# A change to a kernel

A Trainium2 kernel in raw Bass. Each change is traced through the code before it is run; then its result is given, and at the end why.

## The kernel

This version passes the check below. Parts that the changes do not touch are left out, as marked.

~~~python
from contextlib import ExitStack
import concourse.bass as bass
from concourse import mybir
F32 = mybir.dt.float32
BF16 = mybir.dt.bfloat16
I32 = mybir.dt.int32
ALU = mybir.AluOpType
ACT = mybir.ActivationFunctionType
AX = mybir.AxisListType
P = 128
CT = 32
GT = 4
NG = CT // GT
HMAX = 4
# ... lines 15 to 19 left out
PARTS = 3
MG = 7
# ... lines 22 to 31 left out
def program(nc, x, src, dst, layers, ln_w, ln_b, out):
    N, F = x.shape
    E = src.shape[0]
    NB = ceil_div(N, P)
    OT = ceil_div(E, P)
    NC = ceil_div(OT + NB - 1, CT)
    NC += NC % 2
    NT = NC * CT
    TG = ceil_div(NT, P)
    NL = len(layers)
    HS = [lay["att"].shape[0] for lay in layers]
    FS = [h * F for h in HS]
    FP = [max(f, P) for f in FS]
    WR = [FP[l] + HMAX for l in range(NL)]
    WS = [FS[l] + 2 * HS[l] for l in range(NL)]
    KI = [F] + FS[:-1]
# ... lines 48 to 53 stand in the diff
    LASTN = N - (NB - 1) * P
    NPAD = (OT + 1) * P - E
    W_DMAS = [0]
    for l in range(NL):
        W_DMAS.append(W_DMAS[-1] + 16 * (2 * KC[l] + HS[l]))
    W_DMAS = W_DMAS[1:]
    V_DMAS = 16 * 3
    STARTS = [NB * q // MG for q in range(MG + 1)]
    group_of = [q for q in range(MG) for _ in range(STARTS[q], STARTS[q + 1])]
    with ExitStack() as ctx:
        def sb(name, shape, dt=F32):
            return ctx.enter_context(nc.sbuf_tensor(name, shape, dt))
        def sem(name):
            return ctx.enter_context(nc.semaphore(name))
# ... lines 68 to 74 left out
        table = [dram(f"table{l}", (NB * P, WR[l])) for l in range(NL)]
        ring = sb("ring", [P, 2 * CT * WROW])
        acc = sb("acc", [P, NB, WSUM])
        xr_parts = sb("xr_parts", [P, PARTS, NB, FMAX], BF16)
        s_self = sb("s_self", [P, NB, HMAX])
# ... lines 80 to 84 left out
        ones = sb("ones", [P, P])
# ... lines 86 to 90 left out
        pen_f = sb("pen_f", [P, NC, P], BF16)
        pen_b = sb("pen_b", [P, NC, P], BF16)
        chunk_cont = sb("chunk_cont", [1, NC])
        row_pen_f = sb("row_pen_f", [1, NC, CT], BF16)
        row_pen_b = sb("row_pen_b", [1, NC, CT], BF16)
        heads_pen_f = sb("heads_pen_f", [1, HMAX, CT + 1])
        heads_pen_b = sb("heads_pen_b", [1, HMAX, CT])
        carry_pen_f = sb("carry_pen_f", [1, NC, CT], BF16)
        carry_pen_b = sb("carry_pen_b", [1, NC, CT], BF16)
# ... lines 100 to 103 left out
        weighted = sb("weighted", [P, 2, GT, WSUM])
# ... lines 105 to 111 left out
        prob_e = sb("prob_e", [P, 2, CT, HMAX])
        max_e = sb("max_e", [P, 2, CT, HMAX])
        run_in = sb("run_in", [1, HMAX, CT + 1])
        run_row = sb("run_row", [1, HMAX, CT + 1])
        back_row = sb("back_row", [1, HMAX, CT])
        linear = sb("linear", [P, P])
        carry_b = sb("carry_b", [1, HMAX, CT])
        boundary = sb("boundary", [1, 2, HMAX])
        first_hot = sb("first_hot", [1, P])
        carry_col = sb("carry_col", [P, 2 + HMAX])
        rescale = sb("rescale", [P, HMAX])
        bias_out = sb("bias_out", [P, FMAX])
        att_hi = sb("att_hi", [P, FMAX])
        att_lo = sb("att_lo", [P, FMAX])
        att_cols = sb("att_cols", [P, 2, 2 * CT - HMAX])
        node_mask = sb("node_mask", [P, NB])
# ... lines 128 to 133 stand in the diff
        ps_s = ctx.enter_context(nc.psum_tensor("ps_s", [P, 512], F32))
        ps_m = ctx.enter_context(nc.psum_tensor("ps_m", [P, 512], F32))
        ps_o = ctx.enter_context(nc.psum_tensor("ps_o", [P, 2, 512], F32))
        assert 2 * AREA + 4 * FMAX + 8 * NB * HMAX <= 2 * CT * WROW
        spare = ring[:, 2 * AREA:]
        weights = spare[:, 0:4 * FMAX].rearrange("p (k f) -> p k f", k=2)
        small = spare[:, 4 * FMAX:4 * FMAX + 8 * NB * HMAX].rearrange("p (k n) -> p k n", k=8)
        tmp = relu_z[:, :, :, :, :].rearrange("p a t k e -> p (a t k e)").rearrange("p (k f) -> p k f", f=FMAX)
        assert AREA + 4 * FMAX <= CT * WR[0] and max(WR) == WR[0] and (NC - 1) % 2 == 1
        bias_in, bias_rest = (ring[0:PARTS, AREA + k * 2 * FMAX:AREA + (k + 1) * 2 * FMAX] for k in range(2))
        PM_L, PM_F, PM_C, PM_B = P, 2 * P, 3 * P, 3 * P + 2
        PM_PROB, PM_MAX = PM_L, PM_F
# ... lines 146 to 163 left out
        x_in = sem("x_in")
        att_room = sem("att_room")
        vectors_in = sem("vectors_in")
        weights_in = sem("weights_in")
        att_ready = sem("att_ready")
        bias_ready = sem("bias_ready")
        h_ready = sem("h_ready")
        turned = sem("turned")
        turned_out = sem("turned_out")
# ... lines 173 to 186 stand in the diff
        merge_exp = sem("merge_exp")
        merge_weights = sem("merge_weights")
        self_ready = sem("self_ready")
        stat_ready = sem("stat_ready")
        stat_sum = sem("stat_sum")
        x_again_room = sem("x_again_room")
        root_go = sem("root_go")
        root_done = sem("root_done")
        result_ready = sem("result_ready")
# ... lines 196 to 213 left out
        block = ctx.enter_context(nc.Block())
        tile_of, copies = score[0:CT, :], run_bwd[0:CT, 0:P // 2].bitcast(BF16)
        back_in = shifted[0:1, :].rearrange("o (h t) -> o h t", h=HMAX)
        att_new = att_cols[:, :, CT - HMAX:CT]
        def area(which, width):
            o = which * AREA
            return ring[:, o:o + NB * width].rearrange("p (b f) -> p b f", b=NB)
        def turned_in(l):
            return ring[:, AREA:AREA + KC[l] * NB * P].rearrange("p (k n) -> p k n", k=KC[l])
# ... lines 223 to 228 stand in the diff
            v = ring[:, o:o + n]
            return v if dt == F32 else v.bitcast(dt)
        TP = TG * P
        dst_l, dst_f, junk = prep(0, EROW, I32), prep(EROW, EROW), prep(2 * EROW, EROW)
        PR = 3 * EROW
        dst_r, src_r = prep(PR, TP, I32), prep(PR + TP, TP, I32)
        loc_w, valid, key_w, src_w = (prep(PR + k * TP, TP) for k in (2, 3, 4, 5))
        loc_bf = ring[:, PR + 6 * TP:PR + 6 * TP + TP // 2].bitcast(BF16)
# ... lines 237 to 246 left out
        key_t = [ring[:, k * NC * P:(k + 1) * NC * P].rearrange("p (c e) -> p c e", c=NC) for k in range(3)]
        o = 3 * NC * P
# ... lines 249 to 251 left out
        pen_parts = [(pen, c0, min(4, NC - c0)) for pen in (pen_f, pen_b) for c0 in range(0, NC, 4)]
        def rows(l, x2, t, n):
            s = (x2 * CT + t) * WR[l]
            return ring[:, s:s + n * WR[l]].rearrange("p (t w) -> p t w", t=n)
# ... lines 256 to 261 left out
        def edge_phase(eng, l, run):
            b = l * NC
            for c, scores, softmax, old, new in ((b, True, False, False, False), (b + 1, True, True, False, True)):
                run((None, c), scores, softmax, slots((None, c), old, new))
            for k in range(2, NC):
                run((None, b + k), True, True, slots((None, b + k), True, True))
            for c, scores, softmax, old, new in ((b + NC, False, True, True, True), (b + NC + 1, False, False, True, False)):
# ... lines 269 to 278 left out
        def local(l, c, a, b):
            return lin(shift(c, -l * NC), a, b)
        def at_least(eng, s, value):
            if not isinstance(value, int) or value > 0:
                eng.wait_ge(s, value)
# ... lines 284 to 286 left out
        def _(sp):
# ... lines 288 to 321 left out
            def load_vectors(l):
                lay = layers[l]
                for q, name in enumerate(("bl", "br")):
                    sp.dma_start(bias_in[:, q * FS[l]:(q + 1) * FS[l]], broadcast(lay[name], PARTS)).then_inc(vectors_in, 16)
                sp.dma_start(att_hi[:, 0:FS[l]], broadcast(lay["att"].rearrange("h f -> (h f)"))).then_inc(vectors_in, 16)
            def load_weights(l):
                lay = layers[l]
                if l > 0:
                    sp.wait_ge(prepared, l * NC * NG)
                for q, name in enumerate(("Wl", "Wr")):
                    for k in range(KC[l]):
                        sp.dma_start(weights[0:KP[l], k, q * FS[l]:(q + 1) * FS[l]],
                                     lay[name][k * P:k * P + KP[l], :]).then_inc(weights_in, 16)
                with nc.allow_non_contiguous_dma(reason="a column of attention weights"):
                    for h in range(HS[l]):
                        a = h * F % P
                        sp.dma_start(att_new[a:a + F, h * F // P, h:h + 1],
                                     lay["att"][h, :].rearrange("(f o) -> f o", o=1)).then_inc(weights_in, 16)
            def local_destinations(l, c, j):
                at_least(sp, oht_ready, lin(c, NG // 2, j - 1))
                sp.dma_start(locbc[:, j % 2, :],
                             loc_d[bass.ds(local(l, c, CT, j * 2 * GT), 2 * GT), :]
                             .rearrange("t e -> (t e)").rearrange("(o f) -> o f", o=1).partition_broadcast(P)[:, 0, :]
                             ).then_inc(loc_in[j % 2], 16)
            sp.wait_ge(att_room, 1)
            load_vectors(0)
            for l in range(NL):
# ... lines 349 to 355 stand in the diff
                if l == 0:
                    local_destinations(0, (None, 0), 0)
                for c in range(2):
                    for j in range(1, NG // 2 + 1):
                        local_destinations(l, (None, l * NC + c), j)
                for k in range(2, NC):
                    for j in range(1, NG // 2 + 1):
                        local_destinations(l, (None, l * NC + k), j)
                sp.wait_ge(prepared, (l + 1) * NC * NG - NG)
                if l < NL - 1:
                    load_vectors(l + 1)
                sp.dma_start(area(0, WR[l]), table[l].rearrange("(b p) f -> p b f", p=P)).then_inc(table_again, 16)
# ... lines 368 to 373 left out
            sp.dma_start(out[0:(NB - 1) * P, :].rearrange("(b p) f -> p b f", p=P),
                         area(1, F)[:, 0:NB - 1, :]).then_inc(result_out, 16)
            sp.dma_start(out[(NB - 1) * P:N, :], area(1, F)[0:LASTN, NB - 1, :]).then_inc(result_out, 16)
            sp.wait_ge(result_out, 32)
        @block.gpsimd
        def _(pool):
            n = [0]
            def link(ins):
                n[0] += 1
                ins.then_inc(pool_own, 1)
                pool.wait_ge(pool_own, n[0])
# ... lines 385 to 391 left out
            pool.iota(tile_of.rearrange("t (k g h) -> t k g h", k=GT, g=NG), pattern=[[1, GT], [GT, NG], [0, HMAX]],
                      base=0, channel_multiplier=0, allow_small_or_imprecise_dtypes=True)
            pool.memset(ones[:, :], 1.0)
            pool.memset(ones_rows[:, :], 1.0)
# ... lines 396 to 408 left out
            def gather(l, c, first):
# ... lines 410 to 412 left out
                for g in range(NG):
                    at_least(pool, prepared, lin(c, NG, g + 1 - 2 * NG))
# ... lines 415 to 420 left out
            def node_phase(l):
                fs = FS[l]
                pool.wait_ge(vectors_in, V_DMAS * (l + 1))
                pool.tensor_scalar(att_lo[:, 0:fs], att_hi[:, 0:fs], SLOPE_ATT, None, ALU.mult)
                link(pool.tensor_copy(bias_part[:, 0, 0:2 * fs], bias_in[:, 0:2 * fs]))
                pool.tensor_scalar(att_hi[:, 0:fs], att_hi[:, 0:fs], 1.0 - SLOPE_ATT, None, ALU.mult)
                link(pool.tensor_tensor(bias_rest[:, 0:2 * fs], bias_in[:, 0:2 * fs], bias_part[:, 0, 0:2 * fs], ALU.subtract))
                link(pool.tensor_copy(bias_part[:, 1, 0:2 * fs], bias_rest[:, 0:2 * fs]))
                link(pool.tensor_tensor(bias_rest[:, 0:2 * fs], bias_rest[:, 0:2 * fs], bias_part[:, 1, 0:2 * fs], ALU.subtract))
                pool.tensor_scalar(bias_rest[:, 0:2 * fs], bias_rest[:, 0:2 * fs], ident[0:PARTS, 2:3], None, ALU.mult)
                link(pool.tensor_scalar(bias_part[:, 0, 0:2 * fs], bias_part[:, 0, 0:2 * fs], ident[0:PARTS, 0:1], None, ALU.mult))
# ... lines 432 to 473 stand in the diff
                    gather(l, (None, l * NC + k), False)
            for q in range(MG):
                merge(NL - 1, q)
        @block.scalar
        def _(act):
            def relu(l, c, g):
                v = lin(c, NG, g)
                act.wait_ge(z_ready, lin(c, NG, g + 1))
                at_least(act, scored, lin(c, NG, g - 1))
                nk = FP[l] // P
                act.activation(relu_z[:, g % 2, :, 0:nk, :],
                               ps_z[:, g % 2, :, :].rearrange("p a b -> p (a b)")[:, 0:GT * nk * P]
                               .rearrange("p (t k e) -> p t k e", t=GT, k=nk), ACT.Relu).then_inc(relu_ready, 1)
            def linear_part(l, c):
                act.activation(linear[:, :].rearrange("p (k g h) -> p k g h", k=GT, g=NG),
                               rows(l, par(c), 0, CT)[:, :, FP[l]:FP[l] + HMAX].rearrange("p (g k) h -> p k g h", k=GT),
                               ACT.Copy).then_inc(linear_ready, 1)
# ... lines 491 to 494 left out
            def per_edge(l, c):
                act.wait_ge(sm_p, lin(c, SP_, 3))
                for d, o in ((prob_e, PM_PROB), (max_e, PM_MAX)):
                    act.activation(d[:, par(c), :, :].rearrange("p (g k) h -> p k g h", k=GT),
                                   ps_m[:, o:o + P].rearrange("p (k g h) -> p k g h", k=GT, g=NG),
                                   ACT.Copy).then_inc(sm_a, 1)
            def row_penalties(l, c):
                at_least(act, sm_v, lin(c, SV, 8 - SV))
                for d, v in ((heads_pen_f[:, :, 1:CT + 1], row_pen_f), (heads_pen_b[:, :, :], row_pen_b)):
                    ins = act.activation(d, v[:, bass.ds(local(l, c, 1, 0), 1), :].broadcast_to([1, HMAX, CT]), ACT.Copy)
                ins.then_inc(row_pen, 1)
            def weight_columns(l, c, g):
                h = HS[l]
                w = weighted[:, g % 2, :, :]
                act.wait_ge(sm_a, lin(c, SA, 4))
                at_least(act, summed, lin(c, CT, GT * (g - 1)))
                t = slice(g * GT, (g + 1) * GT)
                act.activation(w[:, :, 0:h * (F + 1)].rearrange("p t (h f) -> p t h f", h=h)[:, :, :, F],
                               prob_e[:, par(c), t, 0:h], ACT.Copy)
                act.activation(w[:, :, h * (F + 1):h * (F + 2)], max_e[:, par(c), t, 0:h],
                               ACT.Copy).then_inc(columns, 1)
# ... lines 516 to 531 left out
            def pen_copies():
                for j, (pen, c0, n) in enumerate(pen_parts):
                    act.wait_ge(pens_copied, j + 1)
                    act.activation(pen[:, c0:c0 + n, :], ps_z[:, j // 2 % 2, j % 2, 0:n * P].rearrange("p (c e) -> p c e", c=n),
                                   ACT.Copy).then_inc(pens_ready, 1)
            act.wait_ge(lists_ready, 1)
            for l in range(NL):
                for b in range(NB + 2):
                    if b < NB:
                        act.wait_ge(turned, l * NB + b + 1)
                        act.activation(turned_in(l)[0:KP[l], :, b * P:(b + 1) * P],
                                       ps_z[0:KP[l], b % 4 // 2, b % 2, 0:KC[l] * P].rearrange("p (k n) -> p k n", k=KC[l]),
                                       ACT.Copy).then_inc(turned_out, 1)
# ... lines 545 to 554 stand in the diff
                act.wait_ge(merge_ready, l + 1)
                for k in (2, 3):
                    ins = act.activation(small[:, k, :], small[:, k, :], ACT.Exp)
                ins.then_inc(merge_exp, 1)
            for q, v in enumerate((tiny[:, 3:4], small[:, 2, 0:NB])):
                act.wait_ge(root_go, q + 1)
                act.activation(y_root(q), v, ACT.Sqrt).then_inc(root_done, 1)
        @block.tensor
        def _(pe):
            pe.wait_ge(const_ready, 2)
            pe.wait_ge(counts_ready, 1)
            pe.matmul(ps_m[:, 0:NB - 1], ones[0:EDIV, :], cnt[0:EDIV, :], start=True, stop=True).then_inc(counts_sum, 1)
            pe.wait_ge(keys_ready, 1)
            for g in range(TG):
                if g >= 2:
                    pe.wait_ge(taken, g - 1)
                for k, w in enumerate((loc_w, src_w)):
                    ins = pe.transpose(ps_o[:, g % 2, k * P:(k + 1) * P], w[:, g * P:(g + 1) * P], ident[:, :])
                ins.then_inc(prep_turned, 1)
            def z_tile(l, c, g, k, blk):
                x2, nk = par(c), FP[l] // P
                z = ps_z[:, g % 2, :, :].rearrange("p a b -> p (a b)")
# ... lines 577 to 585 left out
                for q in range(nk):
                    for r in range(PARTS):
                        ins = pe.matmul(zk[q], xr_parts[:, r, bass.ds(blk, 1), q * P:(q + 1) * P].rearrange("p b f -> p (b f)"),
                                        oht[:, g // 2 % 2, (g % 2 * GT + k) * P:(g % 2 * GT + k + 1) * P],
                                        start=False, stop=(r == PARTS - 1 and q == nk - 1))
                if k == GT - 1:
                    ins.then_inc(z_ready, 1)
            def scores_of_group(l, c, g):
                hh, nk = HS[l], FP[l] // P
                if g == 0 and not (c[0] is None and c[1] == l * NC):
                    pe.wait_ge(sm_v, lin(shift(c, -1), SV, 1))
                pe.wait_ge(relu_ready, lin(c, NG, g + 1))
                for q in range(nk):
                    for k in range(GT):
                        ins = pe.matmul(ps_s[k * CT:(k + 1) * CT, 0:P], att_cols[:, q, CT - HMAX * (g + 1):2 * CT - HMAX * (g + 1)],
                                        relu_z[:, g % 2, k, q, :], start=(g == 0 and q == 0), stop=False)
                if g == NG - 1:
                    pe.wait_ge(linear_ready, lin(c, 1, 1))
                    ins = pe.matmul(ps_s[:, 0:P], linear[:, :], ident[:, :], start=False, stop=True)
                ins.then_inc(scored, 1)
            def softmax(l, c, step):
                pe.wait_ge(sm_v, lin(c, SV, (3, 14, 20)[step]))
                if step == 0:
                    at_least(pe, sm_a, lin(c, SA, 0))
                    pe.transpose(ps_m[0:1, PM_L:PM_L + P], run_fwd[:, P - 1:P], ident[:, :])
                    ins = pe.transpose(ps_m[0:1, PM_F:PM_F + P], run_bwd[:, 0:1], ident[:, :])
                elif step == 1:
                    for q, v in enumerate((run_fwd[0:1, :], run_bwd[0:1, :])):
                        pe.matmul(ps_m[:, PM_C + q:PM_C + q + 1], v,
                                  ones[0:1, 0:1], start=True, stop=True)
                    ins = pe.matmul(ps_m[:, PM_B:PM_B + HMAX], first_hot[:, :], boundary[:, 1, :], start=True, stop=True)
                else:
                    pe.wait_ge(sm_a, lin(c, SA, 1))
                    pe.transpose(ps_m[:, PM_PROB:PM_PROB + P], prob_t[:, :], ident[:, :])
                    ins = pe.transpose(ps_m[:, PM_MAX:PM_MAX + P], max_last[:, :], ident[:, :])
                ins.then_inc(sm_p, 1)
            def sum_tile(l, c, g, k):
# ... lines 623 to 625 left out
                at_least(pe, flushed, lin(c, CT, g * GT + k - 1))
                pe.matmul(ps_o[:, k % 2, 0:WS[l]], oh[:, g % 2, k, :], weighted[:, g % 2, k, 0:WS[l]],
                          start=True, stop=True).then_inc(summed, 1)
            def run_chunk(l):
                def run(c, scores, soft, plan):
                    for g, _, sums, _ in plan:
# ... lines 632 to 634 left out
                        for k in range(GT):
                            if scores:
                                z_tile(l, c, g, k, blks[k])
                            if sums:
                                sum_tile(l, *sums, k)
# ... lines 640 to 643 left out
                return run
            def total(q):
                pe.wait_ge(stat_ready, q + 1)
                pe.matmul(ps_m[:, q:q + 1], ones[:, :], tiny[:, q:q + 1], start=True, stop=True).then_inc(stat_sum, 1)
            for l in range(NL):
                if l == 0:
                    pe.wait_ge(x_in, 32)
                pe.wait_ge(att_ready, l + 1)
                for b in range(NB + 1):
# ... lines 653 to 659 stand in the diff
                        ins.then_inc(turned, 1)
                    if b == 0:
                        pe.wait_ge(taken, TG)
                        continue
# ... lines 664 to 686 stand in the diff
        @block.vector
        def _(dve):
            n = [0]
            def link(ins):
                n[0] += 1
                ins.then_inc(dve_own, 1)
                dve.wait_ge(dve_own, n[0])
            dve.memset(acc[:, :, :], 0.0)
# ... lines 695 to 702 left out
            dve.sem_inc(h_ready, MG)
            dve.wait_ge(dst_in, 16)
            link(dve.tensor_copy(dst_f[0:EDIV, :], dst_l[0:EDIV, :]))
            for b in range(1, NB):
                link(dve.tensor_scalar(junk[0:EDIV, :], dst_f[0:EDIV, :], float(b * P), None, ALU.is_lt))
                link(dve.tensor_reduce(cnt[0:EDIV, b - 1:b], junk[0:EDIV, :], AX.X, ALU.add))
# ... lines 709 to 716 left out
            link(dve.tensor_tensor_scan(cmod, cdelta, czero, 0.0, ALU.add, ALU.add))
            link(dve.tensor_tensor(cfloor, cfloor, cmod, ALU.add))
# ... lines 719 to 722 left out
            def wide(v):
                return v.unsqueeze(1).broadcast_to([P, TG, NB - 1])
            link(dve.tensor_tensor(ge3, tile_no[:, :].unsqueeze(2).broadcast_to([P, TG, NB - 1]), wide(cfloor), ALU.is_ge))
            link(dve.tensor_tensor(ged3, ge3, wide(cdelta), ALU.mult))
            link(dve.tensor_reduce(blk_f, ge3, AX.X, ALU.add))
            link(dve.tensor_reduce(run_f, ged3, AX.X, ALU.add))
            link(dve.tensor_tensor(run_f, tile_no[:, :], run_f, ALU.subtract))
# ... lines 730 to 735 left out
            link(dve.tensor_tensor(loc3, dst3, blk128.unsqueeze(2).broadcast_to([P, TG, P]), ALU.subtract))
# ... lines 737 to 739 left out
            link(dve.tensor_scalar(key_w, dst_r, 1.0, None, ALU.add))
            link(dve.tensor_tensor(key_w, key_w, valid, ALU.mult))
            link(dve.tensor_scalar(loc_w, loc_w, 1.0, None, ALU.add))
            link(dve.tensor_tensor(loc_w, loc_w, valid, ALU.mult))
            link(dve.tensor_scalar(loc_w, loc_w, -1.0, None, ALU.add))
# ... lines 745 to 759 left out
            def penalty(o, v):
                link(dve.tensor_scalar(o, v, -1.0, BIG, ALU.add, ALU.mult))
# ... lines 762 to 773 left out
            def node_phase(l):
                hh, fs = HS[l], FS[l]
                if l > 0:
                    merge_weights_of(l - 1)
                    merge(l - 1, 0)
                tab = area(0, WR[l])
                if FP[l] > fs:
                    dve.memset(xr_parts[:, :, :, fs:FP[l]], 0.0)
# ... lines 782 to 818 stand in the diff
                dve.tensor_scalar(oht[:, j % 2, :], locbc[:, j % 2, :], iota_col[:, 0:1], None,
                                  ALU.is_equal).then_inc(oht_ready, 1)
            def softmax(l, c, step):
                def done(k):
                    dve.wait_ge(sm_v, lin(c, SV, k))
                hh = HS[l]
                cl = local(l, c, 1, 0)
                def of_chunk(v):
# ... lines 827 to 835 left out
                if step == 0:
# ... lines 837 to 839 left out
                    dve.tensor_tensor_scan(run_fwd[:, :], flat(of_chunk(pen_f)), score[:, :], -BIG,
                                           ALU.add, ALU.max).then_inc(sm_v, 1)
                    dve.tensor_tensor_scan(run_bwd[:, ::-1], flat(of_chunk(pen_b)), score[:, ::-1],
                                           -BIG, ALU.add, ALU.max).then_inc(sm_v, 1)
                elif step == 1:
# ... lines 845 to 850 left out
                    dve.tensor_tensor_scan(run_row[:, :, :].rearrange("o h t -> o (h t)"),
                                           heads_pen_f[:, :, :].rearrange("o h t -> o (h t)"),
                                           run_in[:, :, :].rearrange("o h t -> o (h t)"), -BIG,
                                           ALU.add, ALU.max).then_inc(sm_v, 1)
                    done(6)
                    dve.tensor_tensor_scan(back_row[:, :, :].rearrange("o h t -> o (h t)")[:, ::-1],
                                           heads_pen_b[:, :, :].rearrange("o h t -> o (h t)")[:, ::-1],
                                           back_in[:, :, :].rearrange("o h t -> o (h t)")[:, ::-1], -BIG,
                                           ALU.add, ALU.max).then_inc(sm_v, 1)
                    done(7)
                    dve.tensor_tensor(placed(run_fwd), tiles(run_row, 0, CT),
                                      of_chunk(carry_pen_f).broadcast_to([1, HMAX, CT]).rearrange("o h (g k) -> o h g k", k=GT),
                                      ALU.add).then_inc(sm_v, 1)
                    done(8)
                    dve.tensor_tensor(carry_b[:, :, 0:CT - 1], back_row[:, :, 1:CT],
                                      of_chunk(carry_pen_b)[:, :, 0:CT - 1].broadcast_to([1, HMAX, CT - 1]),
                                      ALU.add).then_inc(sm_v, 1)
                    dve.tensor_tensor(boundary[:, 0, :], run_in[:, :, 0], back_row[:, :, 0],
                                      ALU.subtract).then_inc(sm_v, 1)
# ... lines 870 to 876 left out
                else:
                    dve.wait_ge(sm_p, lin(c, SP_, 2))
                    dve.tensor_copy(carry_col[:, :], ps_m[:, PM_C:PM_B + HMAX]).then_inc(sm_v, 1)
                    done(15)
                    dve.tensor_tensor_scan(run_fwd[:, :], flat(of_chunk(pen_f)), score[:, :], carry_col[:, 0:1],
                                           ALU.add, ALU.max).then_inc(sm_v, 1)
                    dve.tensor_tensor_scan(run_bwd[:, ::-1], flat(of_chunk(pen_b)), score[:, ::-1],
                                           carry_col[:, 1:2], ALU.add, ALU.max).then_inc(sm_v, 1)
# ... lines 885 to 887 left out
                    dve.tensor_tensor(shifted[:, :], score[:, :], edge_max[:, :], ALU.subtract).then_inc(sm_v, 1)
                    dve.scalar_tensor_tensor(out=max_last[:, ::-1], in0=flat(of_chunk(pen_b)), scalar=-1.0 / BIG,
                                             in1=edge_max[:, ::-1], op0=ALU.mult, op1=ALU.mult).then_inc(sm_v, 1)
            def one_hot(l, c, g):
                dve.tensor_tensor(oh[:, g % 2, :, :], iota_row[:, :].unsqueeze(1).broadcast_to([P, GT, P]),
                                  loc_e[:, bass.ds(local(l, c, CT, g * GT), GT)].unsqueeze(2).broadcast_to([P, GT, P]),
                                  ALU.is_equal)
            def weigh(l, c, g):
                hh = HS[l]
                dve.wait_ge(sm_a, lin(c, SA, 3))
                dve.tensor_tensor(weighted[:, g % 2, :, 0:hh * (F + 1)].rearrange("p t (h f) -> p t h f", h=hh)[:, :, :, 0:F],
                                  rows(l, par(c), g * GT, GT)[:, :, 0:FS[l]].rearrange("p t (h f) -> p t h f", h=hh),
                                  prob_e[:, par(c), g * GT:(g + 1) * GT, 0:hh].unsqueeze(3).broadcast_to([P, GT, hh, F]),
                                  ALU.mult).then_inc(prepared, 1)
            def flush(l, c, t, blk):
                hh = HS[l]
                if t == 0:
                    a = acc[:, bass.ds(blk, 1), 0:hh * (F + 1)].rearrange("p b (h f) -> p (b h) f", h=hh)
                    at_least(dve, flushed, lin(c, CT, 0))
                    dve.tensor_tensor(a, a, rescale[:, 0:hh].unsqueeze(2).broadcast_to([P, hh, F + 1]),
                                      ALU.mult).then_inc(rescaled, 1)
                    dve.wait_ge(rescaled, lin(c, 1, 1))
                a = acc[:, bass.ds(blk, 1), 0:WS[l]].rearrange("p b f -> p (b f)")
                at_least(dve, flushed, lin(c, CT, t))
                dve.wait_ge(summed, lin(c, CT, t + 1))
                dve.tensor_tensor(a, a, ps_o[:, t % 2, 0:WS[l]], ALU.add).then_inc(flushed, 1)
            def run_chunk(l):
                def run(c, scores, soft, plan):
                    for g, before, sums, ahead in plan:
                        if before and sums:
                            blks = blocks_of(dve, l, sums[0], sums[1] * GT - 1, GT)
                        elif sums:
                            blks = (None,) + blocks_of(dve, l, sums[0], sums[1] * GT, GT - 1)
                        elif before:
                            blks = blocks_of(dve, l, before[0], before[1] * GT + GT - 1, 1)
                        if scores and g == 0 and c[0] is None and c[1] == 0:
                            one_hot_t(l, c, 0)
                        if before:
# ... lines 926 to 932 stand in the diff
                        if ahead:
                            one_hot(l, *ahead)
                        if sums:
                            flush(l, sums[0], sums[1] * GT + 1, blks[2])
                        if ahead:
                            weigh(l, *ahead)
                        if sums:
                            flush(l, sums[0], sums[1] * GT + 2, blks[3])
                return run
            def merge_views(l):
                hh = HS[l]
                def v(k):
                    return small[:, k, :].rearrange("p (b h) -> p b h", b=NB)[:, :, 0:hh]
                return hh, FS[l], v, acc[:, :, 0:hh * (F + 1)].rearrange("p b (h f) -> p b h f", h=hh)
            def merge_weights_of(l):
                hh, fs, v, sums = merge_views(l)
                dve.wait_ge(flushed, (l + 1) * NT)
                l_acc, m_acc, self_ = sums[:, :, :, F], acc[:, :, hh * (F + 1):hh * (F + 2)], s_self[:, :, 0:hh]
                if l == 0 or hh < HMAX:
# ... lines 952 to 954 left out
                link(dve.tensor_tensor(v(0), v(0), m_acc, ALU.add))
                link(dve.tensor_tensor(v(1), v(0), self_, ALU.max))
                dve.tensor_tensor(v(2), v(0), v(1), ALU.subtract)
                link(dve.tensor_tensor(v(3), self_, v(1), ALU.subtract))
# ... lines 959 to 961 left out
                link(dve.tensor_tensor(v(4), v(4), v(3), ALU.add))
                link(dve.reciprocal(v(5), v(4)))
                dve.tensor_tensor(v(6), v(2), v(5), ALU.mult)
                link(dve.tensor_tensor(v(7), v(3), v(5), ALU.mult))
                dve.sem_inc(merge_weights, 1)
            def merge(l, q):
                hh, fs, v, sums = merge_views(l)
                b0, b1 = STARTS[q], STARTS[q + 1]
                x_sums = sums[:, b0:b1, :, 0:F]
# ... lines 971 to 982 stand in the diff
            link(dve.memset(att_cols[:, :, :], 0.0))
            dve.sem_inc(att_room, 1)
            for l in range(NL):
                node_phase(l)
                if l == 0:
                    dve.wait_ge(pens_ready, len(pen_parts))
                edge_phase(dve, l, run_chunk(l))
            merge_weights_of(NL - 1)
            for q in range(MG):
# ... lines 992 to 995 left out
            h, sq = area(1, F), area(0, F)
            def over_nodes(v):
                return v.unsqueeze(1).broadcast_to([P, NB, F])
            def over_features(v):
                return v.unsqueeze(2).broadcast_to([P, NB, F])
            def total(q, v):
                link(dve.tensor_reduce(small[:, 0, 0:NB], v, AX.X, ALU.add))
                link(dve.tensor_tensor(small[:, 0, 0:NB], small[:, 0, 0:NB], node_mask[:, :], ALU.mult))
                link(dve.tensor_reduce(tiny[:, q:q + 1], small[:, 0, 0:NB], AX.X, ALU.add))
                dve.sem_inc(stat_ready, 1)
                dve.wait_ge(stat_sum, q + 1)
                link(dve.tensor_scalar(tiny[:, 2 + q:3 + q], ps_m[:, q:q + 1], 1.0 / (N * F), None, ALU.mult))
            def inverse_root(y, v, t, q):
# ... lines 1009 to 1013 left out
                link(dve.tensor_scalar(t, t, -0.5, 1.5, ALU.mult, ALU.add))
                link(dve.tensor_tensor(y, y, t, ALU.mult))
            link(dve.tensor_tensor(h, h, x_place, ALU.add))
            total(0, h)
            link(dve.tensor_scalar(h, h, tiny[:, 2:3], None, ALU.subtract))
            link(dve.tensor_tensor(sq, h, h, ALU.mult))
            total(1, sq)
            link(dve.tensor_scalar(tiny[:, 3:4], tiny[:, 3:4], EPS, None, ALU.add))
# ... lines 1022 to 1024 left out
            link(dve.tensor_tensor(h, h, over_nodes(lnw[:, 1, :]), ALU.add))
            link(dve.tensor_tensor(h, h, x_place, ALU.add))
            mean, rstd, var = (small[:, k, 0:NB] for k in range(3))
            link(dve.tensor_reduce(mean, h, AX.X, ALU.add))
            link(dve.tensor_scalar(mean, mean, 1.0 / F, None, ALU.mult))
            link(dve.tensor_tensor(h, h, over_features(mean), ALU.subtract))
            link(dve.tensor_tensor(sq, h, h, ALU.mult))
            link(dve.tensor_reduce(rstd, sq, AX.X, ALU.add))
            link(dve.tensor_scalar(var, rstd, 1.0 / F, EPS, ALU.mult, ALU.add))
# ... lines 1034 to 1056 left out
~~~

## The check

Each version is built for the chip and then run in the instruction-level simulator with its race detector on. The run must end, and the outputs must be finite and agree with the reference within bounds. A version can fail by a data race, a semaphore race, a deadlock, NaN or inf, wrong values, a read of memory that it has not written, or a refusal by the build. The simulator fills memory that was never written with NaN and refuses most reads of bytes that still belong to an earlier tile.

## Change 1, to the kernel above

~~~diff
--- before.py
+++ after.py
@@ -48,6 +48,7 @@
     KC = [ceil_div(k, P) for k in KI]
     KP = [min(k, P) for k in KI]
     WROW, WSUM, FMAX = max(WR), max(WS), max(FS)
+    KC_MAX = max(KC)
     AREA = NB * WROW
     EDIV = max(d for d in range(1, P + 1) if E % d == 0)
     EROW = E // EDIV
@@ -128,6 +129,7 @@
         bias_part = sb("bias_part", [PARTS, 2, 2 * FMAX], BF16)
         bias_rows = sb("bias_rows", [PARTS, 2 * FMAX], BF16)
         ones_rows = sb("ones_rows", [PARTS, P], BF16)
+        q_cols = sb("q_cols", [P, 3, HMAX])
         lnw = sb("lnw", [P, 2, F])
         tiny = sb("tiny", [P, 8])
         ps_z = ctx.enter_context(nc.psum_tensor("ps_z", [P, 2, 2, 512], F32))
@@ -173,14 +175,16 @@
         projected = sem("projected")
         parted = sem("parted")
         second = sem("second")
-        q_ready = sem("q_ready")
+        q_product = sem("q_product")
+        q_weights = sem("q_weights")
         rest_ready = sem("rest_ready")
-        q_used = sem("q_used")
+        third = sem("third")
+        z_kept = sem("z_kept")
         taken = sem("taken")
         self_scored = sem("self_scored")
         self_summed = sem("self_summed")
         acc_clear = sem("acc_clear")
-        table_ready = sem("table_ready")
+        q_kept = sem("q_kept")
         table_out = sem("table_out")
         table_again = sem("table_again")
         merge_ready = sem("merge_ready")
@@ -223,6 +227,11 @@
         x_place = acc[:, :, 0:F]
         def layer_in(l, b, k):
             return x_place[:, b, :] if l == 0 else area(0, WR[l - 1])[:, b, k * P:k * P + KP[l]]
+        bias_q = bias_part[0:1, :, :].rearrange("p a b -> p (a b)").bitcast(F32)
+        def rest_of(b, n):
+            return tmp[:, 2 + b % 6, 0:n]
+        def q_place(b):
+            return ps_z[:, b % 4 // 2, b % 2, KC_MAX * P:KC_MAX * P + HMAX]
         def bank(b):
             return (ps_o[:, 0, :], ps_o[:, 1, :], ps_s[:, :], ps_m[:, :])[b % 4]
         def prep(o, n, dt=F32):
@@ -349,7 +358,7 @@
                 load_weights(l)
                 for q in range(MG):
                     b0, b1 = STARTS[q], STARTS[q + 1]
-                    sp.wait_ge(table_ready, l * MG + q + 1)
+                    sp.wait_ge(z_kept, l * NB + b1)
                     sp.dma_start(table[l][b0 * P:b1 * P, :].rearrange("(b p) f -> p b f", p=P),
                                  area(0, WR[l])[:, b0:b1, :]).then_inc(table_out, 16)
                 sp.dma_start(bias_out[:, 0:FS[l]], broadcast(layers[l]["bias"])).then_inc(bias_ready, 16)
@@ -432,42 +441,43 @@
                 link(pool.tensor_scalar(bias_part[:, 1, 0:2 * fs], bias_part[:, 1, 0:2 * fs], ident[0:PARTS, 1:2], None, ALU.mult))
                 link(pool.tensor_tensor(bias_part[:, 0, 0:2 * fs], bias_part[:, 0, 0:2 * fs], bias_part[:, 1, 0:2 * fs], ALU.add))
                 link(pool.tensor_tensor(bias_rows[:, 0:2 * fs], bias_part[:, 0, 0:2 * fs], bias_rest[:, 0:2 * fs], ALU.add))
+                link(pool.tensor_tensor(bias_q[:, 0:fs], bias_in[0:1, 0:fs], att_lo[0:1, 0:fs], ALU.mult))
                 pool.wait_ge(weights_in, W_DMAS[l])
                 hh = HS[l]
                 if hh < HMAX:
                     pool.memset(att_new[:, :, hh:HMAX], 0.0)
                 link(pool.tensor_scalar(att_new[:, :, 0:hh], att_new[:, :, 0:hh], 1.0 - SLOPE_ATT, None, ALU.mult))
                 pool.sem_inc(att_ready, 1)
+                for k in range(KC[l]):
+                    ins = pool.tensor_tensor(tmp[0:KP[l], k, 0:fs], weights[0:KP[l], k, 0:fs], att_lo[0:KP[l], 0:fs], ALU.mult)
+                ins.then_inc(q_product, 1)
                 if l > 0:
                     merge(l - 1, 0)
                 for b in range(NB):
                     if l > 0 and b == STARTS[group_of[b]] and group_of[b] + 1 < MG:
                         merge(l - 1, group_of[b] + 1)
-                    if b > 0 and b == STARTS[group_of[b]]:
-                        clear(l, group_of[b] - 1)
-                    pool.wait_ge(parted, l * NB + b + 1)
-                    if l * NB + b >= 2:
-                        pool.wait_ge(q_used, l * NB + b - 1)
-                    pool.tensor_tensor(tmp[:, 3 + b % 2, 0:fs], area(0, WR[l])[:, b, 0:fs], att_lo[:, 0:fs],
-                                       ALU.mult).then_inc(q_ready, 1)
-                clear(l, MG - 1)
-            def clear(l, q):
-                pool.wait_ge(turned, l * NB + STARTS[q + 1])
-                pool.memset(acc[:, STARTS[q]:STARTS[q + 1], :], 0.0).then_inc(acc_clear, 1)
+                    pool.wait_ge(second, l * NB + b + 1)
+                    pool.tensor_tensor(xr_parts[:, 2, b, 0:fs], rest_of(b, fs), xr_parts[:, 1, b, 0:fs],
+                                       ALU.subtract).then_inc(third, 1)
             def merge(l, q):
                 hh = HS[l]
                 if q == 0:
                     pool.wait_ge(table_again, 16 * (l + 1))
                     pool.wait_ge(merge_weights, l + 1)
+                    pool.wait_ge(bias_ready, 16 * (l + 1))
                 b0, b1 = STARTS[q], STARTS[q + 1]
-                xs = area(0, WR[l])[:, b0:b1, 0:FS[l]].rearrange("p b (h f) -> p b h f", h=hh)
+                y = area(0, WR[l])[:, b0:b1, 0:FS[l]]
+                xs = y.rearrange("p b (h f) -> p b h f", h=hh)
                 w = small[:, 7, :].rearrange("p (b h) -> p b h", b=NB)[:, b0:b1, 0:hh]
-                pool.tensor_tensor(xs, xs, w.unsqueeze(3).broadcast_to([P, b1 - b0, hh, F]), ALU.mult).then_inc(self_ready, 1)
+                link(pool.tensor_tensor(xs, xs, w.unsqueeze(3).broadcast_to([P, b1 - b0, hh, F]), ALU.mult))
+                pool.tensor_tensor(y, y, bias_out[:, 0:FS[l]].unsqueeze(1).broadcast_to([P, b1 - b0, FS[l]]),
+                                   ALU.add).then_inc(self_ready, 1)
             for l in range(NL):
                 if l == 0:
                     pool.wait_ge(lists_ready, 1)
                 node_phase(l)
                 pool.wait_ge(table_out, 16 * MG * (l + 1))
+                pool.wait_ge(q_kept, l + 1)
                 for c in range(2):
                     gather(l, (None, l * NC + c), l == 0)
                 for k in range(2, NC):
@@ -545,10 +555,11 @@
                     if b >= 1 and b <= NB:
                         act.wait_ge(projected, l * NB + b)
                         act.activation(area(0, WR[l])[:, b - 1, 0:FS[l]], bank(b - 1)[:, 0:FS[l]], ACT.Copy)
+                        act.activation(area(0, WR[l])[:, b - 1, FP[l]:FP[l] + HS[l]], q_place(b - 1)[:, 0:HS[l]], ACT.Copy)
                         act.activation(xr_parts[:, 0, b - 1, 0:FS[l]], bank(b - 1)[:, FS[l]:2 * FS[l]], ACT.Copy).then_inc(parted, 1)
                     if b >= 2:
                         act.wait_ge(rest_ready, l * NB + b - 1)
-                        act.activation(xr_parts[:, 1, b - 2, 0:FS[l]], tmp[:, 5 + (b - 2) % 3, 0:FS[l]], ACT.Copy).then_inc(second, 1)
+                        act.activation(xr_parts[:, 1, b - 2, 0:FS[l]], rest_of(b - 2, FS[l]), ACT.Copy).then_inc(second, 1)
                 if l == 0:
                     pen_copies()
                 edge_phase(act, l, run_chunk(l))
@@ -653,7 +664,8 @@
                     if b < NB:
                         if b == STARTS[group_of[b]]:
                             pe.wait_ge(h_ready, l * MG + group_of[b] + 1)
-                        at_least(pe, turned_out, l * NB + b - 3 if b >= 4 else 0)
+                        if b >= 4:
+                            pe.wait_ge(parted, l * NB + b - 3)
                         for k in range(KC[l]):
                             ins = pe.transpose(ps_z[0:KP[l], b % 4 // 2, b % 2, k * P:(k + 1) * P],
                                                layer_in(l, b, k), ident[:, :])
@@ -664,23 +676,31 @@
                     a = b - 1
                     pe.wait_ge(turned_out, l * NB + a + 1)
                     if a >= 4:
-                        pe.wait_ge(rest_ready, l * NB + a - 3)
+                        pe.wait_ge(z_kept, l * NB + a - 3)
                     z = bank(a)[:, 0:2 * FS[l]]
                     for k in range(KC[l]):
                         pe.matmul(z, turned_in(l)[0:KP[l], k, a * P:(a + 1) * P],
                                   weights[0:KP[l], k, 0:2 * FS[l]], start=(k == 0), stop=False)
-                    pe.matmul(z, ones_rows[:, :], bias_rows[:, 0:2 * FS[l]], start=False, stop=True).then_inc(projected, 1)
+                    pe.matmul(z, ones_rows[:, :], bias_rows[:, 0:2 * FS[l]], start=False, stop=True)
+                    if a == 0:
+                        pe.wait_ge(q_weights, l + 1)
+                    for k in range(KC[l]):
+                        pe.matmul(q_place(a)[:, 0:HS[l]], turned_in(l)[0:KP[l], k, a * P:(a + 1) * P],
+                                  q_cols[0:KP[l], k, 0:HS[l]], start=(k == 0), stop=False)
+                    pe.matmul(q_place(a)[:, 0:HS[l]], ones[0:1, :], q_cols[0:1, 2, 0:HS[l]], start=False, stop=True
+                              ).then_inc(projected, 1)
                 if l == 0:
                     pe.wait_ge(lists_ready, 1)
                     for j, (pen, c0, n) in enumerate(pen_parts):
                         if j < 4:
-                            pe.wait_ge(turned_out, NB)
+                            pe.wait_ge(parted, NB)
                         else:
                             pe.wait_ge(pens_ready, j - 3)
                         pe.matmul(ps_z[:, j // 2 % 2, j % 2, 0:n * P], copies,
                                   pen[0:CT, c0:c0 + n, :].rearrange("t c e -> t (c e)"), start=True, stop=True
                                   ).then_inc(pens_copied, 1)
                     pe.wait_ge(pens_ready, len(pen_parts))
+                pe.wait_ge(third, (l + 1) * NB)
                 edge_phase(pe, l, run_chunk(l))
             total(0)
             total(1)
@@ -782,37 +802,38 @@
                 dve.wait_ge(att_ready, l + 1)
                 def heads(v):
                     return v.rearrange("p (h f) -> p h f", h=hh)
-                for b in range(NB + 1):
-                    z, rest = tmp[:, b % 3, 0:fs], tmp[:, 5 + b % 3, 0:fs]
-                    if l > 0 and b < NB and b == STARTS[group_of[b]] and group_of[b] + 1 < MG:
+                dve.wait_ge(q_product, l + 1)
+                for k in range(KC[l]):
+                    dve.tensor_reduce(q_cols[0:KP[l], k, 0:hh], heads(tmp[0:KP[l], k, 0:fs]), AX.X, ALU.add)
+                dve.tensor_reduce(q_cols[0:1, 2, 0:hh], heads(bias_q[:, 0:fs]), AX.X, ALU.add).then_inc(q_weights, 1)
+                for b in range(NB):
+                    if l > 0 and b == STARTS[group_of[b]] and group_of[b] + 1 < MG:
                         merge(l - 1, group_of[b] + 1)
-                    if b < NB:
-                        xr = bank(b)[:, fs:2 * fs]
-                        dve.wait_ge(parted, l * NB + b + 1)
-                        if FP[l] > fs:
-                            dve.memset(tab[:, b, fs:WR[l]], 0.0)
-                        dve.tensor_tensor(z, tab[:, b, 0:fs], xr, ALU.add)
-                        dve.tensor_tensor(rest, xr, xr_parts[:, 0, b, 0:fs], ALU.subtract).then_inc(rest_ready, 1)
-                    if b > 0:
-                        a = b - 1
-                        dve.wait_ge(q_ready, l * NB + a + 1)
-                        dve.tensor_reduce(tab[:, a, FP[l]:FP[l] + hh], heads(tmp[:, 3 + a % 2, 0:fs]), AX.X, ALU.add)
-                        dve.wait_ge(second, l * NB + a + 1)
-                        dve.tensor_tensor(xr_parts[:, 2, a, 0:fs], tmp[:, 5 + a % 3, 0:fs], xr_parts[:, 1, a, 0:fs],
-                                          ALU.subtract).then_inc(q_used, 1)
-                        dve.wait_ge(self_scored, l * NB + a + 1)
-                        dve.tensor_reduce(s_self[:, a, 0:hh], heads(tmp[:, a % 3, 0:fs]), AX.X, ALU.add).then_inc(self_summed, 1)
-                    if b < NB:
-                        dve.wait_ge(rest_ready, l * NB + b + 1)
-                        dve.scalar_tensor_tensor(out=z, in0=z, scalar=0.0, in1=att_hi[:, 0:fs], op0=ALU.max,
-                                                 op1=ALU.mult).then_inc(self_scored, 1)
-                    if b > 0:
-                        if a == STARTS[group_of[a] + 1] - 1:
-                            dve.wait_ge(self_summed, l * NB + a + 1)
-                            g = slice(STARTS[group_of[a]], a + 1)
-                            dve.tensor_tensor(s_self[:, g, 0:hh], s_self[:, g, 0:hh], tab[:, g, FP[l]:FP[l] + hh],
-                                              ALU.add).then_inc(table_ready, 1)
-                dve.wait_ge(acc_clear, (l + 1) * MG)
+                    xr = bank(b)[:, fs:2 * fs]
+                    dve.wait_ge(parted, l * NB + b + 1)
+                    if b >= 6:
+                        dve.wait_ge(third, l * NB + b - 5)
+                    dve.tensor_tensor(rest_of(b, fs), xr, xr_parts[:, 0, b, 0:fs], ALU.subtract).then_inc(rest_ready, 1)
+                    if FP[l] > fs:
+                        dve.memset(tab[:, b, fs:FP[l]], 0.0)
+                    dve.tensor_tensor(acc[:, b, 0:fs], tab[:, b, 0:fs], xr, ALU.add).then_inc(z_kept, 1)
+                dve.tensor_copy(s_self[:, :, 0:hh], tab[:, :, FP[l]:FP[l] + hh]).then_inc(q_kept, 1)
+            def self_scores(l, q):
+                hh, fs = HS[l], FS[l]
+                b0, b1 = STARTS[q], STARTS[q + 1]
+                z = acc[:, b0:b1, 0:fs]
+                part = weighted[:, 0, 0, 0:(b1 - b0) * hh].rearrange("p (b h) -> p b h", h=hh)
+                if q == 0:
+                    dve.wait_ge(z_kept, (l + 1) * NB)
+                    dve.wait_ge(q_kept, l + 1)
+                dve.scalar_tensor_tensor(out=z, in0=z, scalar=0.0,
+                                         in1=att_hi[:, 0:fs].unsqueeze(1).broadcast_to([P, b1 - b0, fs]),
+                                         op0=ALU.max, op1=ALU.mult).then_inc(self_scored, 1)
+                dve.wait_ge(self_scored, l * MG + q + 1)
+                dve.tensor_reduce(part, z.rearrange("p b (h f) -> p b h f", h=hh), AX.X, ALU.add).then_inc(self_summed, 1)
+                dve.wait_ge(self_summed, l * MG + q + 1)
+                dve.tensor_tensor(s_self[:, b0:b1, 0:hh], s_self[:, b0:b1, 0:hh], part, ALU.add)
+                dve.memset(acc[:, b0:b1, :], 0.0).then_inc(acc_clear, 1)
             def one_hot_t(l, c, j):
                 dve.wait_ge(loc_in[j % 2], lin(c, 32, 16 * (j // 2 + 1)))
                 at_least(dve, z_ready, lin(c, NG, 2 * j - 2))
@@ -926,7 +947,11 @@
                             flush(l, before[0], before[1] * GT + GT - 1, blks[0])
                         if soft and 0 < g <= SP_:
                             softmax(l, shift(c, -1), g - 1)
+                        if c == (None, l * NC) and g < MG:
+                            self_scores(l, g)
                         if sums:
+                            if c == (None, l * NC + 1) and sums[1] == 0:
+                                dve.wait_ge(acc_clear, (l + 1) * MG)
                             flush(l, sums[0], sums[1] * GT, blks[1])
                         if scores and g % 2 == 1:
                             one_hot_t(l, c, g // 2 + 1)
@@ -971,12 +996,9 @@
                 y = area(0, WR[l])[:, b0:b1, 0:fs]
                 xs = y.rearrange("p b (h f) -> p b h f", h=hh)
                 h = y if l < NL - 1 else area(1, F)[:, b0:b1, :]
-                if q == 0:
-                    dve.wait_ge(bias_ready, 16 * (l + 1))
                 link(dve.tensor_tensor(x_sums, x_sums, v(6)[:, b0:b1, :].unsqueeze(3).broadcast_to([P, b1 - b0, hh, F]), ALU.mult))
                 dve.wait_ge(self_ready, l * MG + q + 1)
                 link(dve.tensor_tensor(xs, x_sums, xs, ALU.add))
-                link(dve.tensor_tensor(y, y, bias_out[:, 0:fs].unsqueeze(1).broadcast_to([P, b1 - b0, fs]), ALU.add))
                 link(dve.scalar_tensor_tensor(out=h, in0=y, scalar=SLOPE_OUT, in1=y, op0=ALU.mult, op1=ALU.max))
                 if l < NL - 1:
                     dve.sem_inc(h_ready, 1)
~~~

### Trace

1. The hunks, in order.
   - `KC_MAX` is added. `q_cols` `[P,3,HMAX]` F32 adds 48 bytes per partition.
   - The semaphores `q_ready`, `q_used` and `table_ready` go. `q_product`, `q_weights`, `third`, `z_kept` and `q_kept` come.
   - New views: `bias_q` over `bias_part`, `rest_of` (`tmp` slots 2..7), `q_place` (`ps_z` columns from `KC_MAX*P`).
   - SP waits `z_kept` before `table_out`.
   - Pool computes `bias_q` and the products W·`att_lo`, takes over the third part, adds the bias in `merge`, and no longer clears `acc`.
   - ACT copies `q_place` to the table columns.
   - PE adds the q matmuls and waits on `parted`, `z_kept`, `q_weights` and `third`.
   - DVE reduces into `q_cols` and keeps z in `acc`. `self_scores` runs in the first chunk and clears `acc`. DVE `merge` loses the bias add and its wait.

2. Bias row. `bias_q` overwrites `bias_part[0:1]`. The last reader of `bias_part` is the linked add into `bias_rows`, so that read is finished. `bias_in` is never scaled. `turned_in` overlays `bias_in`, but PE starts transposing after `att_ready`, which follows `link(... bias_q ...)`. The alias closes.

3. Products. Pool writes `tmp` slots 0 and 1 (`KC` at most 2, as `q_cols` and `weights` allow), and `rest_of` uses slots 2..7. DVE waits `q_product` and increments `q_weights`, and PE waits for that at `a == 0`. In a later layer `tmp` overlays `relu_z`. `weights_in` follows `prepared >= l*NC*NG`, which follows the softmax of the last scored chunk, so PE has finished with `relu_z`. At the other end, relu waits `z_ready`, and PE issues z tiles only after `third >= (l+1)*NB`. Both ends are closed.

4. PSUM banks of `ps_z`. With `KC_MAX = 2`, `q_place` is columns 256:260 of bank a%4. Could the q group's `start=True` damage live data? The transposed data of block a was read before `turned_out >= l*NB+a+1`. The Trainium skill's PSUM page says the start clears only bits, over that bank, and the z group is in `bank(a)`, another bank. Block b=4 writes bank 0 after `parted >= l*NB+1`, and that increment follows ACT's copy of `q_place(0)`. For b=NB-1 the count is l*NB+NB-4, block NB-5. The pen matmuls wait `parted >= NB`. No collision.

5. Projection banks. Block a=4 reuses `ps_o[:,0]` after `z_kept >= l*NB+1`. DVE's `rest` read and its z add of block 0 both precede that increment in its FIFO, and `parted` gives ACT's reads. The first edge matmuls into `ps_s` and `ps_o` follow `third`. They also depend on gathered rows, thus on `table_out` and on every `z_kept`.

6. `rest_of` slots. b=6 reuses slot 2 after `third >= l*NB+1`. Pool's block 0 waited `second`, so ACT's read is over too. b=NB-1 waits for block NB-7. PE reads part 2 only after all of `third`.

7. `acc` as z storage. In layer 0 block b holds x. DVE overwrites it after `parted`, which follows projected, turned_out and turned of b. In layer 1 the sums of group g are consumed by linked `merge` operations before z of group g is written. `self_scores` waits `z_kept`, then `self_scored`, then `self_summed`. The memset follows the reduce and the wait on `self_summed`, which the reduce increments.

8. Clearing against flush. The seven groups run at g=0..6 of run `(None, l*NC)`, where PE also loops over all eight groups. The body of `slots` is left out. The softmax steps of chunk l*NC come in the next run, after every memset. The weigh waits `sm_a`, which follows DVE's later `sm_v` increments, so the first rescale is ordered after the clears wherever the explicit `acc_clear` wait lands. `part` borrows `weighted[:,0,0]`. ACT's columns wait `sm_a` 4, and the prior layer's sums were flushed.

9. Table columns. The old memset covered `fs:WR[l]` and the new one covers `fs:FP[l]`. With hh=1 in a layer, columns FP+1..FP+3 are no longer written, yet `linear_part` reads four. Is that unwritten memory or a wrong result? The final layer adds to x of width F, so hh is 1 there. Its area of width 132 lies inside the earlier area of width 260. `table_again` filled all of that, and the earlier layer with four heads had written every column. The values are stale but finite. They enter only score rows of absent heads; `prob_e`, `rescale` and `s_self` use `0:hh`, and the row scans separate heads by penalties. No consumed value changes.

10. Does that stale DMA read race with a merge write? Group q reads up to b1*132 elements. Previous-layer blocks there have index below b1, and their merges precede `z_kept` in DVE order. Ordered.

11. Deadlock among merges. Pool issues merge g+1 at b=S=STARTS[g], after `second` of S blocks. ACT gives that in iteration S+1, which waits turned S+2, that is block S+1. With groups of two or more, block S+1 is in group g, whose `h_ready` is already given. A group of one would instead need merge g+1 and close a cycle. NB is not printed; the ring assertion with width 260 allows up to 28, and MG=7 asks for NB at least 14. This remains a risk that the printed lines do not settle.

12. Bias in Pool `merge`. `bias_ready >= 16*(l+1)` is met by layer l's own load. The next load of `bias_out` follows all `z_kept` of the next layer, hence every `self_ready`. The multiply is linked before the add, and the sum is algebraically unchanged.

13. Ring reuse. Pool waits `table_out` and `q_kept` before gathering. These cover DVE's copy of q from the table, PE's reads of `weights` and `turned_in` through `projected`, and ACT through `parted`. Instruction operands: Pool touches only SBUF. The q matmuls pair F32 with F32, at matching partitions 0:KP or 0:1.

14. Weighing: no certain fault was found. The riskiest new access is z in `acc`, which lives until the first chunk; it is closed by the `z_kept`, `self_summed` and `acc_clear` waits. The residual doubt is the group size in step 11 and the narrowed memset in step 9. The forecast is a pass.

Verdict before the run: it passes the check (chance of passing: 77 in 100).

### Result

The version passed the check.

## Why change 1 passed

A near version failed with a data race:

~~~text
RaceCondition: Single-core race (core 0)
WRITE(ring) without proper synchronization with prior op READ(ring) which is Pool instruction #46, but this WRITE is only synchronized with Pool instructions through #44.
Prior Instruction I-1128 :  PL TensorTensor out=[dt.float32@relu_z_set+512:[[2048, 1], [1, 256]]] in=[dt.float32@ring_set+6500:[[16640, 1], [1, 256]], dt.float32@att_lo_set:[[256, 1], [1, 256]]] op=AluOpType.mult  update:S[q_product]++1
Current Instruction I-13253 : ACT Activation wait:S[turned]>=1 out=[dt.float32@ring_set+6500:[[16640, 64], [1, 128]]] in=[dt.float32@ps_z_set:[[2048, 64], [1, 128]], 0, 1, 0] func=ActivationFunctionType.Copy  update:S[turned_out]++1
~~~

From that version to this one (the hunks that bear on the fault; 3 others are left out):

~~~diff
--- before.py
+++ after.py
@@ -228,6 +228,7 @@
         def layer_in(l, b, k):
             return x_place[:, b, :] if l == 0 else area(0, WR[l - 1])[:, b, k * P:k * P + KP[l]]
+        bias_q = bias_part[0:1, :, :].rearrange("p a b -> p (a b)").bitcast(F32)
         def rest_of(b, n):
-            return tmp[:, 3 + b % 5, 0:n]
+            return tmp[:, 2 + b % 6, 0:n]
         def q_place(b):
             return ps_z[:, b % 4 // 2, b % 2, KC_MAX * P:KC_MAX * P + HMAX]
@@ -441,4 +442,5 @@
                 link(pool.tensor_tensor(bias_part[:, 0, 0:2 * fs], bias_part[:, 0, 0:2 * fs], bias_part[:, 1, 0:2 * fs], ALU.add))
                 link(pool.tensor_tensor(bias_rows[:, 0:2 * fs], bias_part[:, 0, 0:2 * fs], bias_rest[:, 0:2 * fs], ALU.add))
+                link(pool.tensor_tensor(bias_q[:, 0:fs], bias_in[0:1, 0:fs], att_lo[0:1, 0:fs], ALU.mult))
                 pool.wait_ge(weights_in, W_DMAS[l])
                 hh = HS[l]
@@ -448,6 +450,6 @@
                 pool.sem_inc(att_ready, 1)
                 for k in range(KC[l]):
-                    pool.tensor_tensor(tmp[0:KP[l], k, 0:fs], weights[0:KP[l], k, 0:fs], att_lo[0:KP[l], 0:fs], ALU.mult)
-                pool.tensor_tensor(tmp[0:1, 2, 0:fs], bias_in[0:1, 0:fs], att_lo[0:1, 0:fs], ALU.mult).then_inc(q_product, 1)
+                    ins = pool.tensor_tensor(tmp[0:KP[l], k, 0:fs], weights[0:KP[l], k, 0:fs], att_lo[0:KP[l], 0:fs], ALU.mult)
+                ins.then_inc(q_product, 1)
                 if l > 0:
                     merge(l - 1, 0)
@@ -803,5 +806,5 @@
                 for k in range(KC[l]):
                     dve.tensor_reduce(q_cols[0:KP[l], k, 0:hh], heads(tmp[0:KP[l], k, 0:fs]), AX.X, ALU.add)
-                dve.tensor_reduce(q_cols[0:1, 2, 0:hh], heads(tmp[0:1, 2, 0:fs]), AX.X, ALU.add).then_inc(q_weights, 1)
+                dve.tensor_reduce(q_cols[0:1, 2, 0:hh], heads(bias_q[:, 0:fs]), AX.X, ALU.add).then_inc(q_weights, 1)
                 for b in range(NB):
                     if l > 0 and b == STARTS[group_of[b]] and group_of[b] + 1 < MG:
~~~

The place most easily broken is the end of `bias_in`. It shares ring bytes with `turned_in`: both start at `AREA`, and the message puts Pool's read and ACT's write at `ring_set+6500`. ACT waits only `S[turned]>=1`, so the read is safe only if it completes before PE may transpose, that is before `att_ready`.

In the near version the bias product stood after `pool.sem_inc(att_ready, 1)` and raised only `q_product`, for which neither PE's transpose nor ACT's first copy waits. I-1128 is that product: its output `relu_z_set+512` is `tmp` slot 2. I-13253 is ACT's copy into `turned_in`, ordered with Pool only through #44.

The passing version puts `link(pool.tensor_tensor(bias_q[:, 0:fs], bias_in[0:1, 0:fs], att_lo[0:1, 0:fs], ALU.mult))` before `att_ready`. The link waits for completion, and the chain `att_ready`, transpose, `turned`, ACT orders the write after it. The result goes to `bias_part`, whose last reader, the add into `bias_rows`, is linked. The deciding rule, that every read of aliased bytes must have completed before the overwrite, comes from the message and the waits in the code.

The diff also moves `rest_of` from five slots to six, and three further hunks are not printed. This message does not test them, and their separate effect is not run.

On a chip. No chip run of this version is shown, and a pass in the simulator leaves that open.

The trace in hindsight. The forecast was right. Step 2 decided it: it found the `turned_in` alias and the link ahead of `att_ready`. Step 11 left NB open. The near message's offset 6500 over its row of 16640 = 2·32·260 gives NB = 25, so `STARTS` is 0, 3, 7, 10, 14, 17, 21, 25 and the groups hold 3, 4, 3, 4, 3, 4, 4 blocks, which meets the step's condition of two or more. The pass settles that doubt in the simulator. Step 9 rests on unprinted head counts ("the earlier layer with four heads") and unprinted penalty setup; the pass shows only that no unwritten column spoiled this run. Step 8 leans on the left-out body of `slots`, as it says.

To carry over. When a change adds a read of a buffer that aliases another one, find the semaphore that lets the overwriting chain start, and check that the new read has completed before that increment, not merely been issued near it.
